# A change to a kernel

A Trainium2 kernel in Tile. Each change is traced through the code before it is run; then its result is given, and at the end why.

## The inputs

From the reference program:

~~~python
kernel_name = 'mk_gps_d1_gnn_r8_cc8d86'
~~~

The reference program's inputs, by name, type and shape:

~~~text
x: float32 [1250, 512]
src: int32 [41250]
dst: int32 [41250]
L0_gnn_lin_W: float32 [512, 512]
L0_gnn_lin_b: float32 [512]
L0_gnn_lin_a: float32 [512]
L0_gnn_conv_W1: float32 [2, 512, 512]
L0_gnn_conv_b1: float32 [2, 512]
L0_gnn_conv_a: float32 [2]
L0_gnn_conv_W2: float32 [2, 512, 512]
L0_gnn_conv_b2: float32 [2, 512]
L0_gnn_bn_gamma: float32 [2, 512]
L0_gnn_bn_beta: float32 [2, 512]
L0_mix_w_qkv: float32 [512, 1536]
L0_mix_w_out: float32 [512, 512]
L0_mix_b_out: float32 [512]
L0_mix_ln_scale: float32 [512]
L0_ffn_gfc1_w: float32 [512, 512]
L0_ffn_gfc1_b: float32 [512]
L0_ffn_gfc2_w: float32 [8, 512]
L0_ffn_gfc2_b: float32 [8]
L0_ffn_W1: float32 [256, 512]
L0_ffn_b1: float32 [256]
L0_ffn_W2: float32 [512, 256]
L0_ffn_b2: float32 [512]
L0_ffn_ln_g: float32 [512]
L0_ffn_ln_b: float32 [512]
L0_ffn_tv_W1: float32 [8, 256, 512]
L0_ffn_tv_b1: float32 [8, 256]
L0_ffn_tv_W2: float32 [8, 512, 256]
L0_ffn_tv_b2: float32 [8, 512]
L0_ffn_tv_ln_g: float32 [8, 512]
L0_ffn_tv_ln_b: float32 [8, 512]
~~~

## The kernel

This version passes the check below. Parts that the changes do not touch are left out, as marked.

~~~python
from contextlib import ExitStack
import concourse.bass as bass
import concourse.tile as tile
from concourse import mybir
from concourse.bass import ds
# ... lines 6 to 11 stand in the diff
ALU = mybir.AluOpType
AX = mybir.AxisListType
P = 128
N = 1250
D = 512
DT = D // P
NT = 10
FF = 256
FT = FF // P
NE = 8
HEADS = 8
HD = D // HEADS
LAYERS = 2
# ... lines 25 to 37 stand in the diff
_COLS = {}
def _col(name, n):
    _COLS[name] = (sum(c[1] for c in _COLS.values()), n)
for _name, _n in (
    ("lin_b", DT), ("lin_a", DT), ("b1", LAYERS * DT), ("b2", LAYERS * DT), ("gamma", LAYERS * DT),
    ("beta", LAYERS * DT), ("conv_a", LAYERS), ("g1b", DT), ("g2w", DT * NE), ("g2b", NE),
    ("fb1", FT), ("tvb1", FT * NE),
):
# ... lines 46 to 52 stand in the diff
    e_full: bass.AP,
    e_cols: bass.AP,
    e_tail: bass.AP,
    lin_w: bass.AP,
    conv_w1: bass.AP,
    conv_w2: bass.AP,
    w_qkv: bass.AP,
    w_out: bass.AP,
    g1_w: bass.AP,
    f_w1: bass.AP,
    f_w2: bass.AP,
    tv_w1: bass.AP,
    tv_w2: bass.AP,
    vec: bass.AP,
    g2b_col: bass.AP,
    b_out: bass.AP,
    ln_scale: bass.AP,
    rows9: bass.AP,
    out: bass.AP,
):
    nc = tc.nc
    const = ctx.enter_context(tc.tile_pool(name="const", bufs=1))
    xpool = ctx.enter_context(tc.tile_pool(name="xpool", bufs=1))
    wpool = ctx.enter_context(tc.tile_pool(name="wpool", bufs=4))
    tmp = ctx.enter_context(tc.tile_pool(name="tmp", bufs=2))
    small = ctx.enter_context(tc.tile_pool(name="small", bufs=3))
    psum = ctx.enter_context(tc.tile_pool(name="psum", bufs=8, space=bass.MemoryType.PSUM))
    def bank(dtype=F32):
        return psum.tile([P, 512], dtype, tag="bank", name="bank")
    def large(shape, dtype=F32, name="large"):
        return big.tile(shape, dtype, tag="big", name=name)
    def weight(src, name):
        w = wpool.tile([P, DT, D], F32, tag="w", name=name)
        nc.sync.dma_start(out=w, in_=src.rearrange("(c p) f -> p c f", p=P))
        return w
    eps = const.tile([P, 1], F32, name="eps")
    nc.vector.memset(eps, EPS)
    ident = const.tile([P, P], F32, name="ident")
    make_identity(nc, ident)
    def layer_norm_stats(src, n):
        st = small.tile([P, 6], F32, name="st")
        nc.vector.bn_stats(st[:n], src)
        mv = small.tile([P, 2], F32, name="mv")
        nc.vector.bn_aggr(mv[:n], st[:n])
        rs = small.tile([P, 2], F32, name="rs")
        nc.scalar.activation(rs[:n, 0:1], mv[:n, 1:2], AF.Sqrt, bias=eps[:n])
# ... lines 99 to 102 left out
    def to_features(dst, t, src, n):
        pt = bank()
        for c in range(DT):
            nc.tensor.transpose(pt[:, c * P:c * P + n], src[:, c * P:(c + 1) * P], ident[0:n, 0:n])
        nc.vector.tensor_copy(dst[:, :, t * P:t * P + n],
                              pt.rearrange("p (c n) -> p c n", c=DT)[:, :, 0:n])
    with tc.tile_pool(name="adj", bufs=1) as apool:
        adj = apool.tile([P, NT, N], F32, name="adj")
        with tc.tile_pool(name="early", bufs=1, side="right") as early:
            edges = early.tile([P, NB, 2, J], I32, name="edges")
# ... lines 113 to 118 left out
            x_sb = xpool.tile([P, NT, D], F32, name="x_sb")
# ... lines 120 to 125 left out
            wk = weight(w_qkv[:, D:2 * D], "wk")
            wv = weight(w_qkv[:, 2 * D:3 * D], "wv")
            wq = weight(w_qkv[:, 0:D], "wq")
            wo = weight(w_out, "wo")
            v_sb = const.tile([P, NVEC], F32, name="v_sb")
            nc.scalar.dma_start(out=v_sb, in_=vec)
            bo_bc = const.tile([P, D], F32, name="bo_bc")
            nc.scalar.dma_start(out=bo_bc, in_=b_out.to_broadcast([P, D]))
            ls_bc = const.tile([P, D], F32, name="ls_bc")
            nc.scalar.dma_start(out=ls_bc, in_=ln_scale.to_broadcast([P, D]))
            g2bc = const.tile([NE, 1], F32, name="g2bc")
            nc.scalar.dma_start(out=g2bc, in_=g2b_col)
            def v(name, i=0, n=1):
                at = _COLS[name][0] + i
                return v_sb[:, at:at + n]
            ident16 = early.tile([P, P], F16, name="ident16")
            nc.vector.tensor_copy(ident16, ident)
            zero16 = early.tile([P, 512], F16, name="zero16")
            nc.vector.memset(zero16, 0.0)
            node16 = early.tile([P, N], F16, name="node16")
            nc.gpsimd.iota(node16, pattern=[[1, N]], base=0, channel_multiplier=0,
                           allow_small_or_imprecise_dtypes=True)
            idx = early.tile([P, NB, 2, J], F32, name="idx")
            nc.vector.tensor_copy(idx, edges)
            ends = early.tile([P, 2, NB], F32, name="ends")
            nc.vector.tensor_reduce(ends[:, 0, :], idx[:, :, 1, :], AX.X, ALU.min)
            real = early.tile([P, NB, J], F32, name="real")
            nc.vector.scalar_tensor_tensor(real, idx[:, :, 1, :], float(N), idx[:, :, 1, :],
                                           op0=ALU.is_lt, op1=ALU.mult)
            nc.vector.tensor_reduce(ends[:, 1, :], real, AX.X, ALU.max)
            span = early.tile([NB, 2], F32, name="span")
            for k, op in ((0, ALU.min), (1, ALU.max)):
                pt = bank()
                nc.tensor.transpose(pt[0:NB, 0:P], ends[:, k, :], ident)
                nc.vector.tensor_reduce(span[:, k:k + 1], pt[0:NB, 0:P], AX.X, op)
            first = early.tile([NT, 2], F32, name="first")
            nc.gpsimd.iota(first[:, 0:1], pattern=[[0, 1]], base=0, channel_multiplier=P,
                           allow_small_or_imprecise_dtypes=True)
            nc.gpsimd.iota(first[:, 1:2], pattern=[[0, 1]], base=P - 1, channel_multiplier=P,
                           allow_small_or_imprecise_dtypes=True)
            count = early.tile([NT, NB], F32, name="count")
            nc.gpsimd.iota(count, pattern=[[1, NB]], base=0, channel_multiplier=0,
                           allow_small_or_imprecise_dtypes=True)
            lows, highs = bank(), bank()
            nc.tensor.transpose(lows[0:NT, 0:NB], span[:, 0:1].to_broadcast([NB, NT]), ident[0:NB, 0:NB])
            nc.tensor.transpose(highs[0:NT, 0:NB], span[:, 1:2].to_broadcast([NB, NT]), ident[0:NB, 0:NB])
            hit = early.tile([NT, 3, NB], F32, name="hit")
# ... lines 173 to 184 stand in the diff
            now = early.tile([P, 2, J], F32, name="now")
            oh_s = early.tile([P, J, N], F16, name="oh_s")
            oh_d = early.tile([P, J, P], F16, name="oh_d")
            for t in range(NT):
                n = rows(t)
                acc = [bank() for _ in range(3)]
                def at(s, acc=acc):
                    return acc[s // 4][:, (s % 4) * P:(s % 4 + 1) * P]
                for a in acc:
                    nc.tensor.matmul(a, zero16[:, 0:P], zero16, start=True, stop=False, skip_group_check=True)
                nc.tensor.matmul(at(t), ident16, ident16, start=False, stop=False, skip_group_check=True)
                _, (lo, hi) = nc.values_load_multi_w_load_instructions(
                    bounds_i[t:t + 1, 0:2], min_val=0, max_val=NB,
                    skip_runtime_bounds_check_because="both are counts of edge blocks, from 0 to NB",
                )
                with tc.For_i(lo, hi) as i:
                    i = nc.s_assert_within(i, 0, NB - 1, skip_runtime_bounds_check_because="the loop ends at NB at most")
                    nc.vector.tensor_copy(now, idx[:, ds(i, 1), :, :])
                    for j in range(J):
                        nc.vector.tensor_scalar(oh_s[:, j, :], node16, now[:, 0, j:j + 1], None, op0=ALU.is_equal)
                        nc.vector.tensor_scalar(oh_d[:, j, 0:n], node16[:, t * P:t * P + n], now[:, 1, j:j + 1],
                                                None, op0=ALU.is_equal)
                        for s in range(NT):
                            nc.tensor.matmul(at(s)[0:rows(s), 0:n], oh_s[:, j, s * P:s * P + rows(s)],
                                             oh_d[:, j, 0:n], start=False, stop=False, skip_group_check=True)
                for b, a in enumerate(acc):
                    nc.tensor.matmul(a, zero16[:, 0:P], zero16, start=False, stop=True, skip_group_check=True)
                    k = min(4, NT - 4 * b)
                    nc.vector.tensor_copy(adj[:, 4 * b:4 * b + k, t * P:t * P + n],
                                          a.rearrange("p (s d) -> p s d", s=4)[:, 0:k, 0:n])
        big = ctx.enter_context(tc.tile_pool(name="big", bufs=4, side="right"))
        xn_t = large([P, DT, N], name="xn_t")
        for t in range(NT):
            n = rows(t)
            rs = layer_norm_stats(x_sb[0:n, t, :], n)
            xn = tmp.tile([P, D], F32, tag="row", bufs=3, name="xn")
            nc.scalar.activation(xn[:n], x_sb[0:n, t, :], AF.Identity, bias=rs[:n, 1:2], scale=rs[:n, 0:1])
            to_features(xn_t, t, xn[:n], n)
        k_t = large([P, DT, N], name="k_t")
        k_z = const.tile([P, DT], F32, name="k_z")
        for f in range(DT):
            parts = []
            k_m = small.tile([P, 4], F32, name="k_m")
            for b, (c0, cn) in enumerate(CHUNKS):
                ps = bank()
# ... lines 230 to 235 left out
            k_s = small.tile([P, 3], F32, name="k_s")
            for b, (c0, cn) in enumerate(CHUNKS):
                nc.scalar.activation(k_t[:, f, c0:c0 + cn], parts[b][:, :cn], AF.Exp,
                                     bias=k_m[:, 3:4], accum_out=k_s[:, b:b + 1])
# ... lines 240 to 243 left out
        for t in range(NT):
            n = rows(t)
            pt = bank()
# ... lines 247 to 257 left out
        ctx_t = const.tile([P, DT, P], F32, name="ctx_t")
# ... lines 259 to 268 left out
        mixer = wpool.tile([P, DT, D], F32, tag="w", name="mixer")
# ... lines 270 to 273 left out
        q_t = large([P, DT, N], name="q_t")
# ... lines 275 to 280 left out
            q = tmp.tile([P, HEADS, HD], F32, tag="row", bufs=3, name="q")
            q_s = small.tile([P, 2, HEADS], F32, name="q_s")
# ... lines 283 to 298 left out
            m = tmp.tile([P, D], F32, tag="row", bufs=3, name="m")
# ... lines 300 to 304 left out
        def prelu(dst, ps, cn, bias, slope):
            u = tmp.tile([P, 512], F32, name="u")
            w = tmp.tile([P, 512], F32, name="w")
            nc.scalar.activation(u[:, :cn], ps[:, :cn], AF.Identity, bias=bias)
            nc.vector.tensor_scalar(w[:, :cn], u[:, :cn], 0.0, slope, op0=ALU.min, op1=ALU.mult)
            nc.vector.scalar_tensor_tensor(dst, u[:, :cn], 0.0, w[:, :cn], op0=ALU.max, op1=ALU.add)
        lw = weight(lin_w, "lw")
        h_t = large([P, DT, N], name="h_t")
# ... lines 313 to 344 left out
                st = small.tile([P, len(CHUNKS), 6], F32, name="bst")
# ... lines 346 to 353 left out
                mv = small.tile([P, 2], F32, name="bmv")
                nc.vector.bn_aggr(mv, st)
                sb = small.tile([P, 2], F32, name="bsb")
                nc.scalar.activation(sb[:, 0:1], mv[:, 1:2], AF.Sqrt, bias=eps)
                nc.vector.reciprocal(sb[:, 0:1], sb[:, 0:1])
                nc.vector.tensor_tensor(sb[:, 0:1], sb[:, 0:1], v("gamma", l * DT + f), ALU.mult)
                nc.vector.tensor_tensor(sb[:, 1:2], mv[:, 0:1], sb[:, 0:1], ALU.mult)
                nc.vector.tensor_tensor(sb[:, 1:2], v("beta", l * DT + f), sb[:, 1:2], ALU.subtract)
                nc.scalar.activation(h_t[:, f, :], h_t[:, f, :], AF.Relu, bias=sb[:, 1:2], scale=sb[:, 0:1])
    late = ctx.enter_context(tc.tile_pool(name="late", bufs=1))
    tvp = ctx.enter_context(tc.tile_pool(name="tvp", bufs=3))
    gw = weight(g1_w, "gw")
    r9 = late.tile([NE + 1, 3, D], F32, name="r9")
    nc.sync.dma_start(out=r9, in_=rows9)
    m1 = late.tile([P, DT, FF], F32, name="m1")
    nc.sync.dma_start(out=m1, in_=f_w1.rearrange("(c p) f -> p c f", p=P))
    m2 = late.tile([P, FT, D], F32, name="m2")
    nc.sync.dma_start(out=m2, in_=f_w2.rearrange("(c p) f -> p c f", p=P))
    mix9 = late.tile([NE + 1, P], F32, name="mix9")
    nc.vector.memset(mix9, 1.0 - NE * LN_MERGE)
    nc.vector.memset(mix9[0:NE, :], LN_MERGE)
    ln_g = late.tile([P, D], F32, name="ln_g")
    ln_b = late.tile([P, D], F32, name="ln_b")
    for dst, k in ((ln_g, 1), (ln_b, 2)):
        ps = bank()
        nc.tensor.matmul(ps, mix9, r9[:, k, :], start=True, stop=True)
        nc.scalar.copy(dst, ps)
    xn2 = large([P, NT, D], name="xn2")
    xn2_t = large([P, DT, N], name="xn2_t")
    for t in range(NT):
        n = rows(t)
        pt = bank()
# ... lines 386 to 388 left out
        rs = layer_norm_stats(x_sb[0:n, t, :], n)
# ... lines 390 to 392 left out
    gs = late.tile([P, DT, len(CHUNKS)], F32, name="gs")
    for f in range(DT):
        for b, (c0, cn) in enumerate(CHUNKS):
# ... lines 396 to 401 left out
    gm = late.tile([P, DT], F32, name="gm")
    nc.vector.tensor_reduce(gm, gs, AX.X, ALU.add)
    nc.vector.tensor_scalar(gm, gm, 1.0 / N, None, op0=ALU.mult)
    pg, pg9 = bank(), bank()
    for f in range(DT):
        nc.tensor.matmul(pg[:, 0:NE], gm[:, f:f + 1].to_broadcast([P, P]), v("g2w", f * NE, NE),
                         start=(f == 0), stop=(f == DT - 1))
    for f in range(DT):
        nc.tensor.matmul(pg9[0:NE, 0:P], v("g2w", f * NE, NE), gm[:, f:f + 1].to_broadcast([P, P]),
                         start=(f == 0), stop=(f == DT - 1))
    gate = late.tile([P, NE], F32, name="gate")
    nc.vector.tensor_tensor(gate, pg[:, 0:NE], v("g2b", 0, NE), ALU.add)
    gate9 = late.tile([NE + 1, P], F32, name="gate9")
    nc.vector.memset(gate9, 1.0)
    nc.vector.tensor_scalar(gate9[0:NE, :], pg9[0:NE, 0:P], g2bc, None, op0=ALU.add)
    for e in range(NE):
        t1 = tvp.tile([P, DT, FF], F32, name="t1")
        nc.sync.dma_start(out=t1, in_=tv_w1[e].rearrange("(c p) f -> p c f", p=P))
        nc.vector.scalar_tensor_tensor(m1.rearrange("p c f -> p (c f)"), t1.rearrange("p c f -> p (c f)"),
                                       gate[:, e:e + 1], m1.rearrange("p c f -> p (c f)"),
                                       op0=ALU.mult, op1=ALU.add)
        t2 = tvp.tile([P, FT, D], F32, name="t2")
        nc.sync.dma_start(out=t2, in_=tv_w2[e].rearrange("(c p) f -> p c f", p=P))
        nc.scalar.activation(t2, t2, AF.Copy, scale=gate[:, e:e + 1])
        nc.gpsimd.tensor_tensor(m2, m2, t2, ALU.add)
    mb = late.tile([P, FT, NE], F32, name="mb")
    for f in range(FT):
        nc.vector.tensor_tensor(mb[:, f, :], v("tvb1", f * NE, NE), gate, ALU.mult)
    mb1 = late.tile([P, FT], F32, name="mb1")
    nc.vector.tensor_reduce(mb1, mb, AX.X, ALU.add)
    nc.vector.tensor_tensor(mb1, mb1, v("fb1", 0, FT), ALU.add)
    a_t = large([P, FT, N], name="a_t")
    for f in range(FT):
        for c0, cn in CHUNKS:
            ps = bank()
            for c in range(DT):
                nc.tensor.matmul(ps[:, :cn], m1[:, c, f * P:(f + 1) * P], xn2_t[:, c, c0:c0 + cn],
                                 start=(c == 0), stop=(c == DT - 1))
            nc.scalar.activation(a_t[:, f, c0:c0 + cn], ps[:, :cn], AF.Relu, bias=mb1[:, f:f + 1])
    for t in range(NT):
        n = rows(t)
        ps = bank()
        nc.tensor.matmul(ps[:n], gate9[:, 0:n], r9[:, 0, :], start=True, stop=False)
        for f in range(FT):
            nc.tensor.matmul(ps[:n], a_t[:, f, t * P:t * P + n], m2[:, f, :], start=False, stop=(f == FT - 1))
        m = tmp.tile([P, D], F32, tag="row", bufs=3, name="m")
        nc.vector.tensor_tensor(m[:n], ps[:n], xn2[0:n, t, :], ALU.add)
        rs = layer_norm_stats(m[:n], n)
        nc.scalar.activation(m[:n], m[:n], AF.Identity, bias=rs[:n, 1:2], scale=rs[:n, 0:1])
# ... lines 451 to 456 stand in the diff
    return a.T
def kernel(**inputs):
    import numpy as np
    import concourse.bacc as bacc
    from concourse.bass_utils import run_bass_kernel_spmd
    g = {k: np.asarray(a) for k, a in inputs.items()}
    T = lambda a: np.ascontiguousarray(np.swapaxes(a, -1, -2))
    e = np.stack([g["src"], g["dst"]])
    full, rest = e[:, :NBF * EB], e[:, NBF * EB:]
    every = lambda a: np.broadcast_to(a.reshape(1, -1), (P, a.size))
    vec = {
        "lin_b": _feat(g["L0_gnn_lin_b"]), "lin_a": _feat(g["L0_gnn_lin_a"]),
        "b1": _feat(g["L0_gnn_conv_b1"]), "b2": _feat(g["L0_gnn_conv_b2"]),
        "gamma": _feat(g["L0_gnn_bn_gamma"]), "beta": _feat(g["L0_gnn_bn_beta"]),
        "conv_a": every(g["L0_gnn_conv_a"]), "g1b": _feat(g["L0_ffn_gfc1_b"]),
        "g2w": T(g["L0_ffn_gfc2_w"]).reshape(DT, P, NE).transpose(1, 0, 2).reshape(P, DT * NE),
        "g2b": every(g["L0_ffn_gfc2_b"]), "fb1": _feat(g["L0_ffn_b1"]),
        "tvb1": T(g["L0_ffn_tv_b1"]).reshape(FT, P, NE).transpose(1, 0, 2).reshape(P, FT * NE),
    }
    arrays = {
        "x": g["x"],
        "e_full": full.reshape(2, NBF, P, J).transpose(2, 1, 0, 3),
        "e_cols": rest[:, :RC * P].reshape(2, RC, P).transpose(2, 0, 1),
        "e_tail": rest[:, RC * P:].reshape(2, RR, 1).transpose(1, 0, 2),
        "lin_w": T(g["L0_gnn_lin_W"]),
        "conv_w1": T(g["L0_gnn_conv_W1"]), "conv_w2": T(g["L0_gnn_conv_W2"]),
        "w_qkv": g["L0_mix_w_qkv"], "w_out": g["L0_mix_w_out"],
        "g1_w": T(g["L0_ffn_gfc1_w"]),
        "f_w1": T(g["L0_ffn_W1"]), "f_w2": T(g["L0_ffn_W2"]),
        "tv_w1": T(g["L0_ffn_tv_W1"]), "tv_w2": T(g["L0_ffn_tv_W2"]),
        "vec": np.concatenate([vec[k] for k in _COLS], axis=1),
        "g2b_col": g["L0_ffn_gfc2_b"].reshape(NE, 1),
        "b_out": g["L0_mix_b_out"].reshape(1, D), "ln_scale": g["L0_mix_ln_scale"].reshape(1, D),
        "rows9": np.stack([
            np.concatenate([g["L0_ffn_tv_b2"], g["L0_ffn_b2"][None]]),
            np.concatenate([g["L0_ffn_tv_ln_g"], g["L0_ffn_ln_g"][None]]),
            np.concatenate([g["L0_ffn_tv_ln_b"], g["L0_ffn_ln_b"][None]]),
        ], axis=1),
    }
    arrays = {f"in_{k}": np.ascontiguousarray(a) for k, a in arrays.items()}
    nc = bacc.Bacc("TRN2", target_bir_lowering=False, num_devices=1)
    args = [nc.dram_tensor(k, a.shape, mybir.dt.from_np(a.dtype), kind="ExternalInput").ap()
            for k, a in arrays.items()]
    args.append(nc.dram_tensor("out", (N, D), F32, kind="ExternalOutput").ap())
    with tile.TileContext(nc) as tc:
# ... lines 502 to 504 left out
~~~

## The check

Each version is built for the chip and then run in the instruction-level simulator with its race detector on. The run must end, and the outputs must be finite and agree with the reference within bounds. A version can fail by a data race, a semaphore race, a deadlock, NaN or inf, wrong values, a read of memory that it has not written, or a refusal by the build. The simulator fills memory that was never written with NaN and refuses most reads of bytes that still belong to an earlier tile. Tile gives a tile its slot at its first write; tiles of one tag take their slots in the order in which the code first writes them, while other ready work may be reordered; a deadlock over slots is found when the kernel is built.

## Change 1, to the kernel above

~~~diff
--- before.py
+++ after.py
@@ -6,6 +6,7 @@
 from concourse.masks import make_identity
 from concourse._compat import with_exitstack
 F32 = mybir.dt.float32
+F32R = mybir.dt.float32r
 F16 = mybir.dt.float16
 I32 = mybir.dt.int32
 AF = mybir.ActivationFunctionType
@@ -25,13 +26,17 @@
 EPS = 1e-5
 LN_MERGE = 0.03
 EDGES = 41250
-J = 8
+J = 4
 EB = P * J
 NB = (EDGES + EB - 1) // EB
 NBF = EDGES // EB
 REST = EDGES - NBF * EB
 RC, RR = divmod(REST, P)
 FAR = 4096
+W = 24
+SHARED = 3
+BIG = 1024
+LATER = ((29, 418), (56, 834))
 CHUNKS = [(0, 418), (418, 416), (834, 416)]
 def rows(t):
     return min(P, N - t * P)
@@ -46,7 +51,7 @@
     _col(_name, _n)
 NVEC = sum(c[1] for c in _COLS.values())
 @with_exitstack
-def graph_block(
+def general_block(
     ctx: ExitStack,
     tc: tile.TileContext,
     x: bass.AP,
@@ -173,12 +178,12 @@
             nc.vector.tensor_scalar(hit[:, 0, :], lows[0:NT, 0:NB], first[:, 1:2], None, op0=ALU.is_le)
             nc.vector.scalar_tensor_tensor(hit[:, 0, :], highs[0:NT, 0:NB], first[:, 0:1], hit[:, 0, :],
                                            op0=ALU.is_ge, op1=ALU.mult)
-            nc.vector.scalar_tensor_tensor(hit[:, 1, :], hit[:, 0, :], -64.0, count, op0=ALU.mult, op1=ALU.add)
+            nc.vector.scalar_tensor_tensor(hit[:, 1, :], hit[:, 0, :], -128.0, count, op0=ALU.mult, op1=ALU.add)
             nc.vector.scalar_tensor_tensor(hit[:, 2, :], count, 1.0, hit[:, 0, :], op0=ALU.add, op1=ALU.mult)
             bounds = early.tile([NT, 2], F32, name="bounds")
             nc.vector.tensor_reduce(bounds[:, 0:1], hit[:, 1, :], AX.X, ALU.min)
             nc.vector.tensor_reduce(bounds[:, 1:2], hit[:, 2, :], AX.X, ALU.max)
-            nc.vector.scalar_tensor_tensor(bounds[:, 0:1], bounds[:, 0:1], 64.0, bounds[:, 1:2],
+            nc.vector.scalar_tensor_tensor(bounds[:, 0:1], bounds[:, 0:1], 128.0, bounds[:, 1:2],
                                            op0=ALU.add, op1=ALU.min)
             bounds_i = early.tile([NT, 2], I32, name="bounds_i")
             nc.vector.tensor_copy(bounds_i, bounds)
@@ -451,6 +456,611 @@
         nc.gpsimd.tensor_tensor(m[:n], m[:n], ln_g[:n], ALU.mult)
         nc.vector.tensor_tensor(m[:n], m[:n], x_sb[0:n, t, :], ALU.add)
         nc.sync.dma_start(out=out[t * P:t * P + n, :], in_=m[:n])
+@with_exitstack
+def usual_block(
+    ctx: ExitStack,
+    tc: tile.TileContext,
+    x: bass.AP,
+    e_full: bass.AP,
+    e_cols: bass.AP,
+    e_tail: bass.AP,
+    lin_w: bass.AP,
+    conv_w1: bass.AP,
+    conv_w2: bass.AP,
+    w_qkv: bass.AP,
+    w_out: bass.AP,
+    g1_w: bass.AP,
+    f_w1: bass.AP,
+    f_w2: bass.AP,
+    tv_w1: bass.AP,
+    tv_w2: bass.AP,
+    vec: bass.AP,
+    g2b_col: bass.AP,
+    b_out: bass.AP,
+    ln_scale: bass.AP,
+    rows9: bass.AP,
+    out: bass.AP,
+):
+    nc = tc.nc
+    const = ctx.enter_context(tc.tile_pool(name="const", bufs=1))
+    wpool = ctx.enter_context(tc.tile_pool(name="wpool", bufs=3))
+    tmp = ctx.enter_context(tc.tile_pool(name="tmp", bufs=2))
+    small = ctx.enter_context(tc.tile_pool(name="small", bufs=4))
+    psum = ctx.enter_context(tc.tile_pool(name="psum", bufs=8, space=bass.MemoryType.PSUM))
+    big = ctx.enter_context(tc.tile_pool(name="big", bufs=1))
+    def bank(dtype=F32):
+        return psum.tile([P, 512], dtype, tag="bank", name="bank")
+    def large(place, shape, dtype=F32, name="large"):
+        return big.tile(shape, dtype, tag=place, name=name)
+    def weight(src, name):
+        w = wpool.tile([P, DT, D], F32, tag="w", name=name)
+        nc.sync.dma_start(out=w, in_=src.rearrange("(c p) f -> p c f", p=P))
+        return w
+    def gemm(ps, cn, lhs, rhs, k=DT):
+        for c in range(k):
+            nc.tensor.matmul(ps[:, :cn], lhs(c), rhs(c), start=(c == 0), stop=(c == k - 1))
+    ident = const.tile([P, P], F32, name="ident")
+    make_identity(nc, ident)
+    eps = const.tile([P, 1], F32, name="eps")
+    nc.vector.memset(eps, EPS)
+    def spread(src, n):
+        st = small.tile([P, 6], F32, name="st")
+        nc.vector.bn_stats(st[:n], src)
+        mv = small.tile([P, 2], F32, name="mv")
+        nc.vector.bn_aggr(mv[:n], st[:n])
+        rs = small.tile([P, 2], F32, name="rs")
+        nc.scalar.activation(rs[:n, 0:1], mv[:n, 1:2], AF.Sqrt, bias=eps[:n])
+        return mv, rs
+    def inverse(mv, rs, n):
+        nc.vector.reciprocal(rs[:n, 0:1], rs[:n, 0:1])
+        nc.vector.scalar_tensor_tensor(rs[:n, 1:2], mv[:n, 0:1], -1.0, rs[:n, 0:1],
+                                       op0=ALU.mult, op1=ALU.mult)
+    def normal(dst, src, rs, n):
+        nc.scalar.activation(dst, src, AF.Identity, bias=rs[:n, 1:2], scale=rs[:n, 0:1])
+    def to_features(dst, t, src, n):
+        pt = bank()
+        for c in range(DT):
+            nc.tensor.transpose(pt[:, c * P:c * P + n], src[:, c * P:(c + 1) * P], ident[0:n, 0:n])
+        nc.scalar.copy(dst[:, :, t * P:t * P + n], pt.rearrange("p (c n) -> p c n", c=DT)[:, :, 0:n])
+    def prelu(dst, ps, cn, bias, slope):
+        u = tmp.tile([P, CHUNKS[0][1]], F32, tag="xt", bufs=4, name="u")
+        nc.scalar.activation(dst, ps[:, :cn], AF.Relu, bias=v(*bias))
+        nc.scalar.activation(u[:, :cn], ps[:, :cn], AF.Relu, bias=minus(*bias), scale=-1.0)
+        nc.vector.scalar_tensor_tensor(dst, u[:, :cn], minus(*slope), dst, op0=ALU.mult, op1=ALU.add)
+    flags = const.tile([1, 4], F32, name="flags")
+    unusual = const.tile([1, 1], I32, name="unusual")
+    graph = ctx.enter_context(ExitStack())
+    apool = graph.enter_context(tc.tile_pool(name="adj", bufs=1, side="right"))
+    count = ctx.enter_context(ExitStack())
+    early = count.enter_context(tc.tile_pool(name="early", bufs=1))
+    hot = count.enter_context(tc.tile_pool(name="hot", bufs=4))
+    v_sb = const.tile([P, NVEC], F32, name="v_sb")
+    nc.scalar.dma_start(out=v_sb, in_=vec)
+    def v(name, i=0, n=1):
+        at = _COLS[name][0] + i
+        return v_sb[:, at:at + n]
+    m_sb = const.tile([P, NVEC], F32, name="m_sb")
+    nc.gpsimd.tensor_scalar(m_sb, v_sb, -1.0, None, op0=ALU.mult)
+    def minus(name, i=0):
+        at = _COLS[name][0] + i
+        return m_sb[:, at:at + 1]
+    x_in = large("D", [P, NT, D], name="x_in")
+    def x_load(t):
+        n = rows(t)
+        nc.sync.dma_start(out=x_in[0:n, t, :], in_=x[t * P:t * P + n, :])
+    edges = early.tile([P, NB, 2, J], I32, name="edges")
+    nc.vector.memset(edges[:, NBF, :, :], FAR)
+    lw = wpool.tile([P, DT, D], F32, tag="w", name="lw")
+    def lw_load(f):
+        nc.sync.dma_start(out=lw[:, :, f * P:(f + 1) * P],
+                          in_=lin_w[:, f * P:(f + 1) * P].rearrange("(c p) f -> p c f", p=P))
+    for t in range(4):
+        x_load(t)
+    lw_load(0)
+    nc.sync.dma_start(out=edges[:, 0:NBF, :, :], in_=e_full)
+    if RC:
+        nc.sync.dma_start(out=edges[:, NBF, :, 0:RC], in_=e_cols)
+    if RR:
+        nc.sync.dma_start(out=edges[0:RR, NBF, :, RC:RC + 1], in_=e_tail)
+    for f in range(1, DT):
+        lw_load(f)
+    for t in range(4, NT):
+        x_load(t)
+    wk = weight(w_qkv[:, D:2 * D], "wk")
+    wv = weight(w_qkv[:, 2 * D:3 * D], "wv")
+    bo_bc = const.tile([P, D], F32, name="bo_bc")
+    nc.sync.dma_start(out=bo_bc, in_=b_out.to_broadcast([P, D]))
+    ls_bc = const.tile([P, D], F32, name="ls_bc")
+    nc.sync.dma_start(out=ls_bc, in_=ln_scale.to_broadcast([P, D]))
+    g2bc = const.tile([NE, 1], F32, name="g2bc")
+    nc.sync.dma_start(out=g2bc, in_=g2b_col)
+    count16 = early.tile([P, NT * W], F16, name="count16")
+    nc.gpsimd.iota(count16, pattern=[[1, NT * W]], base=0, channel_multiplier=0,
+                   allow_small_or_imprecise_dtypes=True)
+    ctx_t = const.tile([P, DT, P], F32, name="ctx_t")
+    nc.gpsimd.memset(ctx_t, 0.0)
+    adj_r = apool.tile([P, NT, N], F32R, name="adj")
+    adj = adj_r.bitcast(F32)
+    nc.gpsimd.memset(adj, 0.0)
+    for t in range(NT):
+        n = rows(t)
+        nc.gpsimd.tensor_copy(adj_r[0:n, t, t * P:t * P + n], ident[0:n, 0:n])
+    xn = large("A", [P, NT, D], name="xn")
+    xn_t = large("B", [P, DT, N], name="xn_t")
+    def x_tiles(ts):
+        for t in ts:
+            n = rows(t)
+            mv, rs = spread(x_in[0:n, t, :], n)
+            inverse(mv, rs, n)
+            normal(xn[0:n, t, :], x_in[0:n, t, :], rs, n)
+            to_features(xn_t, t, xn[0:n, t, :], n)
+    x_tiles(range(4))
+    e_d = early.tile([P, NB, J], F32, name="e_d")
+    nc.vector.tensor_copy(e_d, edges[:, :, 1, :])
+    ends = early.tile([P, 2, NB], F32, name="ends")
+    nc.vector.tensor_reduce(ends[:, 0, :], e_d, AX.X, ALU.min)
+    real = early.tile([P, NB, J], F32, name="real")
+    nc.vector.scalar_tensor_tensor(real, e_d, float(N), e_d, op0=ALU.is_lt, op1=ALU.mult)
+    nc.vector.tensor_reduce(ends[:, 1, :], real, AX.X, ALU.max)
+    span = early.tile([NB, 2], F32, name="span")
+    for k, op in ((0, ALU.min), (1, ALU.max)):
+        pt = bank()
+        nc.tensor.transpose(pt[0:NB, 0:P], ends[:, k, :], ident)
+        nc.vector.tensor_reduce(span[:, k:k + 1], pt[0:NB, 0:P], AX.X, op)
+    lows, highs = bank(), bank()
+    nc.tensor.transpose(lows[:, 0:NB], span[:, 0:1].to_broadcast([NB, P]), ident[0:NB, 0:NB])
+    nc.tensor.transpose(highs[:, 0:NB], span[:, 1:2].to_broadcast([NB, P]), ident[0:NB, 0:NB])
+    base = early.tile([P, NB], F32, name="base")
+    nc.vector.tensor_scalar(base, lows[:, 0:NB], float(N - W), None, op0=ALU.min)
+    base_i = early.tile([1, NB], I32, name="base_i")
+    nc.vector.tensor_copy(base_i, base[0:1, :])
+    lo = early.tile([1, NB], F32, name="lo")
+    nc.vector.tensor_copy(lo, lows[0:1, 0:NB])
+    test = early.tile([1, 4, NB], F32, name="test")
+    nc.vector.memset(test, 0.0)
+    nc.vector.tensor_tensor(test[:, 0, :], highs[0:1, 0:NB], base[0:1, :], ALU.subtract)
+    nc.vector.tensor_scalar(test[:, 0, :], test[:, 0, :], float(W), None, op0=ALU.is_ge)
+    nc.vector.tensor_tensor(test[:, 1, 0:NB - 1], highs[0:1, 0:NB - 1], lo[:, 1:NB], ALU.is_gt)
+    nc.vector.tensor_tensor(test[:, 2, 0:NB - SHARED], highs[0:1, 0:NB - SHARED], lo[:, SHARED:NB], ALU.is_ge)
+    for k, (b, node) in enumerate(LATER):
+        nc.vector.tensor_scalar(test[:, 3, k:k + 1], lo[:, b:b + 1], float(node), None, op0=ALU.is_lt)
+    nc.vector.tensor_reduce(flags[:, 0:1], test.rearrange("p a b -> p (a b)"), AX.X, ALU.max)
+    nc.vector.tensor_copy(unusual, flags[:, 0:1])
+    s_hi = early.tile([P, NB, J], I32, name="s_hi")
+    nc.vector.tensor_scalar(s_hi, edges[:, :, 0, :], 7, None, op0=ALU.logical_shift_right)
+    s_lo = early.tile([P, NB, J], F32, name="s_lo")
+    nc.vector.scalar_tensor_tensor(s_lo, s_hi, -float(P), edges[:, :, 0, :], op0=ALU.mult, op1=ALU.add)
+    key = e_d
+    nc.vector.tensor_tensor(key, e_d, base.unsqueeze(2).to_broadcast([P, NB, J]), ALU.subtract)
+    nc.vector.tensor_scalar(real, key, float(W), float(BIG), op0=ALU.is_ge, op1=ALU.mult)
+    nc.vector.tensor_tensor(key, key, real, ALU.add)
+    nc.vector.scalar_tensor_tensor(key, s_hi, float(W), key, op0=ALU.mult, op1=ALU.add)
+    held, state = [], {"block": 0, "due": 0.0, "at": []}
+    def ahead(share):
+        state["due"] += share
+        while state["block"] < min(NB, state["due"]):
+            b = state["block"]
+            state["block"] += 1
+            oh_s = hot.tile([P, J, P], F16, name="oh_s")
+            oh_k = hot.tile([P, J, NT * W], F16, name="oh_k")
+            for j in range(J):
+                nc.vector.tensor_scalar(oh_s[:, j, :], count16[:, 0:P], s_lo[:, b, j:j + 1], None,
+                                        op0=ALU.is_equal)
+                nc.vector.tensor_scalar(oh_k[:, j, :], count16, key[:, b, j:j + 1], None, op0=ALU.is_equal)
+            held.append((b, oh_s, oh_k))
+    def behind(keep=2):
+        while len(held) > keep:
+            b, oh_s, oh_k = held.pop(0)
+            if b % 16 == 0:
+                k = min(16, NB - b)
+                _, state["at"] = nc.values_load_multi_w_load_instructions(
+                    base_i[0:1, b:b + k], engines=[mybir.EngineType.DVE], min_val=0, max_val=N - W,
+                    skip_runtime_bounds_check_because="both ends are taken from 0 to N - W",
+                )
+            ps = bank()
+            for j in range(J):
+                nc.tensor.matmul(ps[:, 0:NT * W], oh_s[:, j, :], oh_k[:, j, :], start=(j == 0), stop=(j == J - 1))
+            at = ds(state["at"][b % 16], W)
+            nc.vector.tensor_tensor(adj_r[:, :, at], adj[:, :, at],
+                                    ps[:, 0:NT * W].rearrange("p (s d) -> p s d", s=NT), ALU.add)
+    PACE = 1.2
+    h_t = large("C", [P, DT, N], name="h_t")
+    for b, (c0, cn) in enumerate(CHUNKS):
+        for f in range(DT):
+            ps = bank()
+            gemm(ps, cn, lambda c: lw[:, c, f * P:(f + 1) * P], lambda c: xn_t[:, c, c0:c0 + cn])
+            if b == 0 and f == 0:
+                x_tiles(range(4, 7))
+            if b == 1 and f == 0:
+                x_tiles(range(7, NT))
+            if b or f > 1:
+                ahead(PACE)
+            prelu(h_t[:, f, c0:c0 + cn], ps, cn, ("lin_b", f), ("lin_a", f))
+            behind()
+    wo = weight(w_out, "wo")
+    kk = large("D", [P, NT * D], name="kk")
+    k_z = const.tile([P, DT], F32, name="k_z")
+    mixer = const.tile([P, DT, D], F32, name="mixer")
+    def k_rows(f):
+        return kk[:, f % 2 * N:(f % 2 + 1) * N]
+    def k_nodes(f):
+        return kk[:, 2 * N + f % 2 * NT * P:2 * N + (f % 2 + 1) * NT * P].rearrange("p (t k) -> p t k", t=NT)
+    def k_stage(f):
+        parts = []
+        k_m = small.tile([P, 4], F32, name="k_m")
+        for b, (c0, cn) in enumerate(CHUNKS):
+            ps = bank()
+            gemm(ps, cn, lambda c: wk[:, c, f * P:(f + 1) * P], lambda c: xn_t[:, c, c0:c0 + cn])
+            nc.vector.tensor_reduce(k_m[:, b:b + 1], ps[:, :cn], AX.X, ALU.max)
+            parts.append(ps)
+            if b < 2:
+                ahead(PACE)
+                behind()
+        nc.vector.tensor_reduce(k_m[:, 3:4], k_m[:, 0:3], AX.X, ALU.max, negate=True)
+        k_s = small.tile([P, 4], F32, name="k_s")
+        for b, (c0, cn) in enumerate(CHUNKS):
+            nc.scalar.activation(k_rows(f)[:, c0:c0 + cn], parts[b][:, :cn], AF.Exp,
+                                 bias=k_m[:, 3:4], accum_out=k_s[:, b:b + 1])
+        ahead(PACE)
+        behind()
+        nc.vector.tensor_reduce(k_s[:, 3:4], k_s[:, 0:3], AX.X, ALU.add)
+        nc.vector.tensor_scalar(k_s[:, 3:4], k_s[:, 3:4], float(N) * HD ** 0.5, None, op0=ALU.mult)
+        nc.vector.reciprocal(k_z[:, f:f + 1], k_s[:, 3:4])
+    def k_turn(f):
+        for t0 in (0, 4, 8):
+            pt = bank()
+            for t in range(t0, min(t0 + 4, NT)):
+                n = rows(t)
+                nc.tensor.transpose(pt[0:n, (t - t0) * P:(t - t0 + 1) * P], k_rows(f)[:, t * P:t * P + n], ident)
+            if t0 < 8:
+                nc.scalar.copy(k_nodes(f)[:, t0:t0 + 4, :], pt.rearrange("p (t k) -> p t k", t=4))
+            else:
+                for t in (8, 9):
+                    n = rows(t)
+                    nc.scalar.copy(k_nodes(f)[0:n, t, :], pt[0:n, (t - t0) * P:(t - t0 + 1) * P])
+    def k_gather(f):
+        ps = bank()
+        for c in range(DT):
+            for t in range(NT):
+                n = rows(t)
+                nc.tensor.matmul(ps[:, c * P:(c + 1) * P], xn[0:n, t, c * P:(c + 1) * P], k_nodes(f)[0:n, t, :],
+                                 start=(t == 0), stop=(t == NT - 1))
+            if c % 2:
+                ahead(1.5 * PACE)
+                behind()
+        g_t = tmp.tile([P, DT, P], F32, tag="xt", bufs=4, name="g_t")
+        nc.scalar.copy(g_t, ps.rearrange("p (c k) -> p c k", c=DT))
+        return g_t
+    def k_context(f, g_t):
+        ps = bank()
+        gemm(ps, P, lambda c: wv[:, c, f * P:(f + 1) * P], lambda c: g_t[:, c, :])
+        for r in (0, HD):
+            nc.vector.tensor_copy(ctx_t[r:r + HD, f, r:r + HD], ps[r:r + HD, r:r + HD])
+    def k_mixer(f):
+        ps = bank()
+        nc.tensor.matmul(ps, ctx_t[:, f, :], wo[:, f, :], start=True, stop=True)
+        nc.scalar.activation(mixer[:, f, :], ps, AF.Copy, scale=k_z[:, f:f + 1])
+    k_stage(0)
+    k_stage(1)
+    k_turn(0)
+    k_stage(2)
+    g_0 = k_gather(0)
+    k_turn(1)
+    k_stage(3)
+    w1 = weight(conv_w1[0], "w1")
+    k_context(0, g_0)
+    g_1 = k_gather(1)
+    k_turn(2)
+    k_mixer(0)
+    k_context(1, g_1)
+    g_2 = k_gather(2)
+    k_turn(3)
+    k_mixer(1)
+    k_context(2, g_2)
+    g_3 = k_gather(3)
+    k_mixer(2)
+    def y_stage(l, h_t, w1, places, between):
+        y_h = large(places[0], [P, NT, D], F32R, name="y_h")
+        y_l = large(places[1], [P, NT, D], F32R, name="y_l")
+        for t in range(NT):
+            n = rows(t)
+            ps = bank()
+            for c in range(DT):
+                nc.tensor.matmul(ps[:n], h_t[:, c, t * P:t * P + n], w1[:, c, :], start=(c == 0), stop=(c == DT - 1))
+            nc.scalar.copy(y_h[0:n, t, :], ps[:n])
+            nc.vector.tensor_tensor(y_l[0:n, t, :], ps[:n], y_h[0:n, t, :].bitcast(F32), ALU.subtract)
+            between(t)
+        return y_h, y_l
+    def z_stage(l, ys, place, between):
+        z_t = large(place, [P, DT, N], name="z_t")
+        for b, (c0, cn) in enumerate(CHUNKS):
+            for f in range(DT):
+                ps = bank()
+                for s in range(NT):
+                    n = rows(s)
+                    for y in ys:
+                        nc.tensor.matmul(ps[:, :cn], y[0:n, s, f * P:(f + 1) * P], adj_r[0:n, s, c0:c0 + cn],
+                                         start=(s == 0 and y is ys[0]), stop=(s == NT - 1 and y is ys[1]))
+                prelu(z_t[:, f, c0:c0 + cn], ps, cn, ("b1", l * DT + f), ("conv_a", l))
+                between(b * DT + f)
+        return z_t
+    def h_stage(l, z_t, w2, place, between):
+        h_t = large(place, [P, DT, N], name="h_t")
+        for f in range(DT):
+            st = small.tile([P, len(CHUNKS), 6], F32, name="bst")
+            for b, (c0, cn) in enumerate(CHUNKS):
+                ps = bank()
+                gemm(ps, cn, lambda c: w2[:, c, f * P:(f + 1) * P], lambda c: z_t[:, c, c0:c0 + cn])
+                nc.scalar.activation(h_t[:, f, c0:c0 + cn], ps[:, :cn], AF.Identity, bias=v("b2", l * DT + f))
+                nc.vector.bn_stats(st[:, b, :], h_t[:, f, c0:c0 + cn])
+                if b < 2:
+                    between(f * 3 + b)
+            mv = small.tile([P, 2], F32, name="bmv")
+            nc.vector.bn_aggr(mv, st)
+            sb = small.tile([P, 2], F32, name="bsb")
+            nc.scalar.activation(sb[:, 0:1], mv[:, 1:2], AF.Sqrt, bias=eps)
+            nc.vector.reciprocal(sb[:, 0:1], sb[:, 0:1])
+            nc.vector.tensor_tensor(sb[:, 0:1], sb[:, 0:1], v("gamma", l * DT + f), ALU.mult)
+            nc.vector.tensor_tensor(sb[:, 1:2], mv[:, 0:1], sb[:, 0:1], ALU.mult)
+            nc.vector.tensor_tensor(sb[:, 1:2], v("beta", l * DT + f), sb[:, 1:2], ALU.subtract)
+            for c0, cn in CHUNKS:
+                nc.scalar.activation(h_t[:, f, c0:c0 + cn], h_t[:, f, c0:c0 + cn], AF.Relu,
+                                     bias=sb[:, 1:2], scale=sb[:, 0:1])
+            between(f * 3 + 2)
+        return h_t
+    def with_blocks(t):
+        ahead(1.2 * PACE)
+        behind()
+        if t == 1:
+            k_context(3, g_3)
+        if t == 2:
+            k_mixer(3)
+    ys = y_stage(0, h_t, w1, ("A", "D"), with_blocks)
+    wq = weight(w_qkv[:, 0:D], "wq")
+    w2 = weight(conv_w2[0], "w2")
+    q_live, m_live = {}, {}
+    def q_first(t):
+        n = rows(t)
+        ps = bank()
+        for c in range(DT):
+            nc.tensor.matmul(ps[:n], xn_t[:, c, t * P:t * P + n], wq[:, c, :], start=(c == 0), stop=(c == DT - 1))
+        q = tmp.tile([P, HEADS, HD], F32, tag="row", bufs=3, name="q")
+        q_s = small.tile([P, 2, HEADS], F32, name="q_s")
+        heads = ps.rearrange("p (h d) -> p h d", h=HEADS)
+        nc.vector.tensor_reduce(q_s[:n, 0, :], heads[:n], AX.X, ALU.max)
+        nc.vector.tensor_tensor(q[:n], heads[:n], q_s[:n, 0, :].unsqueeze(2).to_broadcast([n, HEADS, HD]),
+                                ALU.subtract)
+        nc.scalar.activation(q[:n], q[:n], AF.Exp)
+        q_live[t] = q, q_s
+    def q_second(t):
+        n = rows(t)
+        q, q_s = q_live[t]
+        nc.vector.tensor_reduce(q_s[:n, 1, :], q[:n], AX.X, ALU.add)
+        nc.vector.reciprocal(q_s[:n, 1, :], q_s[:n, 1, :])
+        nc.vector.tensor_tensor(q[:n], q[:n], q_s[:n, 1, :].unsqueeze(2).to_broadcast([n, HEADS, HD]), ALU.mult)
+    def q_third(t):
+        q, _ = q_live.pop(t)
+        to_features(place["q_t"], t, q.rearrange("p h d -> p (h d)")[:rows(t)], rows(t))
+    def m_first(t):
+        n = rows(t)
+        q_t = place["q_t"]
+        ps = bank()
+        for h in range(DT):
+            nc.tensor.matmul(ps[:n], q_t[:, h, t * P:t * P + n], mixer[:, h, :], start=(h == 0), stop=(h == DT - 1))
+        xt = tmp.tile([P, D], F32, tag="xt", bufs=4, name="xt")
+        nc.sync.dma_start(out=xt[:n], in_=x[t * P:t * P + n, :])
+        m = tmp.tile([P, D], F32, tag="row", bufs=3, name="m")
+        nc.vector.tensor_tensor(m[:n], ps[:n], bo_bc[:n], ALU.add)
+        m_live[t] = (m, xt) + spread(m[:n], n)
+    def m_second(t):
+        n = rows(t)
+        m, xt, mv, rs = m_live.pop(t)
+        inverse(mv, rs, n)
+        normal(m[:n], m[:n], rs, n)
+        nc.gpsimd.tensor_tensor(m[:n], m[:n], ls_bc[:n], ALU.mult)
+        nc.gpsimd.tensor_tensor(place["x_sb"][0:n, t, :], xt[:n], m[:n], ALU.add)
+    place = {}
+    q_list = []
+    for t in range(NT + 2):
+        if t < NT:
+            q_list.append((q_first, t))
+        if 1 <= t <= NT:
+            q_list.append((q_second, t - 1))
+        if t >= 2:
+            q_list.append((q_third, t - 2))
+    def with_q(i):
+        if i < 4:
+            ahead((NB - state["due"]) / (4 - i))
+            behind(2 if i < 3 else 0)
+        if i == 3:
+            count.close()
+            more = ctx.enter_context(tc.tile_pool(name="more", bufs=1))
+            place["q_t"] = more.tile([P, DT, N], F32, name="q_t")
+        if i > 3:
+            for _ in range(4 if i < 11 else len(q_list)):
+                if q_list:
+                    step, t = q_list.pop(0)
+                    step(t)
+    z_t = z_stage(0, ys, "C", with_q)
+    place["x_sb"] = large("B", [P, NT, D], name="x_sb")
+    w1 = weight(conv_w1[1], "w1")
+    def with_mix(i):
+        if i < 9:
+            if i < 8:
+                m_first(i)
+            if i > 0:
+                m_second(i - 1)
+    h_t = h_stage(0, z_t, w2, "A", with_mix)
+    w2 = weight(conv_w2[1], "w2")
+    ys = y_stage(1, h_t, w1, ("C", "D"), lambda t: None)
+    z_t = z_stage(1, ys, "A", lambda i: None)
+    gw = weight(g1_w, "gw")
+    graph.close()
+    late = ctx.enter_context(tc.tile_pool(name="late", bufs=1, side="right"))
+    r9 = late.tile([NE + 1, 3, D], F32, name="r9")
+    nc.sync.dma_start(out=r9, in_=rows9)
+    m1 = late.tile([P, DT, FF], F32, name="m1")
+    nc.sync.dma_start(out=m1, in_=f_w1.rearrange("(c p) f -> p c f", p=P))
+    m2 = late.tile([P, FT, D], F32, name="m2")
+    nc.sync.dma_start(out=m2, in_=f_w2.rearrange("(c p) f -> p c f", p=P))
+    t1s, t2s = [], []
+    def tv_pair(tile_, e0, src, dst, inner):
+        for e in (e0, e0 + 1):
+            part = tile_[:, (e - e0) * 1024:(e - e0 + 1) * 1024]
+            part = part.rearrange("p (c f) -> p c f", f=inner)
+            nc.sync.dma_start(out=part, in_=src[e].rearrange("(c p) f -> p c f", p=P))
+            dst.append(part)
+    for e in (0, 2, 4):
+        tv_pair(late.tile([P, 2 * DT * FF], F32, name=f"t1_{e}"), e, tv_w1, t1s, FF)
+    mix9 = late.tile([NE + 1, P], F32, name="mix9")
+    nc.vector.memset(mix9, 1.0 - NE * LN_MERGE)
+    nc.vector.memset(mix9[0:NE, :], LN_MERGE)
+    ln_g = late.tile([P, D], F32, name="ln_g")
+    ln_b = late.tile([P, D], F32, name="ln_b")
+    x_sb = place["x_sb"]
+    def with_rest(i):
+        if i == 4:
+            for dst, k in ((ln_g, 1), (ln_b, 2)):
+                ps = bank()
+                nc.tensor.matmul(ps, mix9, r9[:, k, :], start=True, stop=True)
+                nc.scalar.copy(dst, ps)
+        if i == 10:
+            m_first(8)
+        if i == 11:
+            m_second(8)
+            m_first(9)
+            m_second(9)
+    h_t = h_stage(1, z_t, w2, "C", with_rest)
+    xn2 = large("A", [P, NT, D], name="xn2")
+    xn2_t = large("D", [P, DT, N], name="xn2_t")
+    turned, live = {}, {}
+    EARLY = 5
+    def turn(t, fs):
+        n = rows(t)
+        if t not in turned:
+            turned[t] = bank()
+        for f in fs:
+            nc.tensor.transpose(turned[t][0:n, f * P:(f + 1) * P], h_t[:, f, t * P:t * P + n], ident)
+    def add_up(t):
+        n = rows(t)
+        nc.vector.tensor_tensor(x_sb[0:n, t, :], x_sb[0:n, t, :], turned.pop(t)[0:n, :], ALU.add)
+        live[t] = spread(x_sb[0:n, t, :], n)
+    def settle(t):
+        n = rows(t)
+        mv, rs = live.pop(t)
+        inverse(mv, rs, n)
+        normal(xn2[0:n, t, :], x_sb[0:n, t, :], rs, n)
+        nc.gpsimd.tensor_tensor(x_sb[0:n, t, :], x_sb[0:n, t, :], ln_b[:n], ALU.add)
+    gs = late.tile([P, DT, len(CHUNKS)], F32, name="gs")
+    def gates(b):
+        c0, cn = CHUNKS[b]
+        for f in range(DT):
+            ps = bank()
+            gemm(ps, cn, lambda c: gw[:, c, f * P:(f + 1) * P], lambda c: xn2_t[:, c, c0:c0 + cn])
+            u = tmp.tile([P, CHUNKS[0][1]], F32, tag="xt", bufs=4, name="u")
+            nc.scalar.activation(u[:, :cn], ps[:, :cn], AF.Relu, bias=v("g1b", f), accum_out=gs[:, f, b:b + 1])
+    for t in range(EARLY):
+        turn(t, range(DT - 1))
+    for t in range(NT + 2):
+        if t < NT:
+            turn(t, range(DT - 1, DT) if t < EARLY else range(DT))
+            add_up(t)
+        if 1 <= t <= NT:
+            settle(t - 1)
+        if t >= 2:
+            to_features(xn2_t, t - 2, xn2[0:rows(t - 2), t - 2, :], rows(t - 2))
+        if t == 5:
+            gates(0)
+        if t == 8:
+            gates(1)
+    gates(2)
+    tv_pair(wpool.tile([P, 2 * DT * FF], F32, tag="w", name="t1_6"), 6, tv_w1, t1s, FF)
+    tv_pair(wpool.tile([P, 2 * FT * D], F32, tag="w", name="t2_0"), 0, tv_w2, t2s, D)
+    rest = big.tile([P, 4 * FT * D], F32, tag="C", name="rest")
+    tv_pair(rest[:, 0:2 * FT * D], 2, tv_w2, t2s, D)
+    tv_pair(rest[:, 2 * FT * D:4 * FT * D], 4, tv_w2, t2s, D)
+    tv_pair(wpool.tile([P, 2 * FT * D], F32, tag="w", name="t2_6"), 6, tv_w2, t2s, D)
+    gm = late.tile([P, DT], F32, name="gm")
+    nc.vector.tensor_reduce(gm, gs, AX.X, ALU.add)
+    nc.vector.tensor_scalar(gm, gm, 1.0 / N, None, op0=ALU.mult)
+    pg, pg9 = bank(), bank()
+    for f in range(DT):
+        nc.tensor.matmul(pg[:, 0:NE], gm[:, f:f + 1].to_broadcast([P, P]), v("g2w", f * NE, NE),
+                         start=(f == 0), stop=(f == DT - 1))
+    for f in range(DT):
+        nc.tensor.matmul(pg9[0:NE, 0:P], v("g2w", f * NE, NE), gm[:, f:f + 1].to_broadcast([P, P]),
+                         start=(f == 0), stop=(f == DT - 1))
+    gate = late.tile([P, NE], F32, name="gate")
+    nc.vector.tensor_tensor(gate, pg[:, 0:NE], v("g2b", 0, NE), ALU.add)
+    gate9 = late.tile([NE + 1, P], F32, name="gate9")
+    nc.gpsimd.memset(gate9, 1.0)
+    a_t = late.tile([P, FT, N], F32, name="a_t")
+    parts = [(f, b, bank()) for f in range(FT) for b in range(len(CHUNKS))]
+    for c in range(DT):
+        for e in range(NE):
+            nc.vector.scalar_tensor_tensor(m1[:, c, :], t1s[e][:, c, :], gate[:, e:e + 1], m1[:, c, :],
+                                           op0=ALU.mult, op1=ALU.add)
+        if c == 0:
+            nc.vector.tensor_scalar(gate9[0:NE, :], pg9[0:NE, 0:P], g2bc, None, op0=ALU.add)
+            mb = late.tile([P, FT, NE], F32, name="mb")
+            for f in range(FT):
+                nc.vector.tensor_tensor(mb[:, f, :], v("tvb1", f * NE, NE), gate, ALU.mult)
+            mb1 = late.tile([P, FT], F32, name="mb1")
+            nc.vector.tensor_reduce(mb1, mb, AX.X, ALU.add)
+            nc.vector.tensor_tensor(mb1, mb1, v("fb1", 0, FT), ALU.add)
+        for f, b, ps in parts:
+            c0, cn = CHUNKS[b]
+            nc.tensor.matmul(ps[:, :cn], m1[:, c, f * P:(f + 1) * P], xn2_t[:, c, c0:c0 + cn],
+                             start=(c == 0), stop=(c == DT - 1))
+            if c == DT - 1:
+                nc.scalar.activation(a_t[:, f, c0:c0 + cn], ps[:, :cn], AF.Relu, bias=mb1[:, f:f + 1])
+        if c == 0:
+            ps = bank()
+            nc.tensor.matmul(ps, gate9, r9[:, 0, :], start=True, stop=True)
+            b2m = late.tile([P, D], F32, name="b2m")
+            nc.scalar.copy(b2m, ps)
+            for t in range(NT):
+                n = rows(t)
+                nc.gpsimd.tensor_tensor(xn2[0:n, t, :], xn2[0:n, t, :], b2m[:n], ALU.add)
+    for f in range(FT):
+        for e in range(NE):
+            nc.vector.scalar_tensor_tensor(m2[:, f, :], t2s[e][:, f, :], gate[:, e:e + 1], m2[:, f, :],
+                                           op0=ALU.mult, op1=ALU.add)
+    last = {}
+    def out_first(t):
+        n = rows(t)
+        ps = bank()
+        for f in range(FT):
+            nc.tensor.matmul(ps[:n], a_t[:, f, t * P:t * P + n], m2[:, f, :], start=(f == 0), stop=(f == FT - 1))
+        m = tmp.tile([P, D], F32, tag="row", bufs=3, name="m")
+        nc.vector.tensor_tensor(m[:n], ps[:n], xn2[0:n, t, :], ALU.add)
+        last[t] = (m,) + spread(m[:n], n)
+    def out_second(t):
+        n = rows(t)
+        m, mv, rs = last[t]
+        inverse(mv, rs, n)
+        normal(m[:n], m[:n], rs, n)
+        where = nc.gpsimd if t < NT - 1 else nc.vector
+        where.tensor_tensor(m[:n], m[:n], ln_g[:n], ALU.mult)
+    def out_third(t):
+        n = rows(t)
+        m = last.pop(t)[0]
+        where = nc.gpsimd if t % 3 == 1 else nc.vector
+        where.tensor_tensor(m[:n], m[:n], x_sb[0:n, t, :], ALU.add)
+        nc.sync.dma_start(out=out[t * P:t * P + n, :], in_=m[:n])
+    for t in range(NT + 2):
+        if t < NT:
+            out_first(t)
+        if 1 <= t <= NT:
+            out_second(t - 1)
+        if t >= 2:
+            out_third(t - 2)
+    return nc.values_load(unusual, min_val=0, max_val=1,
+                          skip_runtime_bounds_check_because="it is the result of comparisons")
+def graph_block(tc, *args):
+    unusual = usual_block(tc, *args)
+    with tc.If(unusual > 0):
+        general_block(tc, *args)
 def _feat(a):
     import numpy as np
     a = np.asarray(a).reshape(-1, P)
~~~

### Trace

1. Hunks in order.
   - `F32R` is added.
   - `J` goes from 8 to 4, and `W`, `SHARED`, `BIG` and `LATER` are added.
   - `graph_block` is renamed `general_block`.
   - The sentinel 64 becomes 128 in two lines.
   - `usual_block` is new. Its pools are `const`, `wpool` (3), `tmp`, `small` (4), `psum` (8 banks), `big` (tags A to D), `adj` (right side), `early`, `hot` (4), then `more`, then `late` (right side).
   - A new `graph_block` runs `usual_block`, then `general_block` inside `tc.If(unusual > 0)`.

2. Constants.
   - EB = 512, NB = ceil(41250/512) = 81, NBF = 80, REST = 290, RC = 2, RR = 34.
   - The tail writes `edges[:, NBF, :, 0:2]` and `edges[0:34, NBF, :, 2:3]`, both within J = 4. The memset to `FAR` fills the remainder of that block first.
   - Can the sentinel 64 still serve with 81 blocks? It was replaced by 128, which exceeds 81. In the min, a hit gives count-128 and a miss gives count, so adding 128 recovers the lowest hit. This closes.

3. Tags of `big`, in write order.
   - A: `xn`, `y_h`(0), `h_t` of `h_stage(0)`, `z_t`(1), `xn2`. The last read of `xn` is `k_gather(3)`, ahead of `y_stage(0)`. `y_h`(0) ends with `z_stage(0)`, and `z_t`(1) ends with `h_stage(1)`.
   - B: `xn_t`, `x_sb`. `q_first` is the last reader of `xn_t`, and `with_q(11)` drains the whole list before `x_sb` is written.
   - C: `h_t`, `z_t`(0), `y_h`(1), `h_t`, `rest`. Each predecessor's last read comes earlier in the code; `turn` ends before `rest`.
   - D: `x_in`, `kk`, `y_l`, `y_l`, `xn2_t`. `kk` needs 2·1250 + 2·1280 = 5060 of 5120 columns.
   - No circular wait appears among them.

4. `wpool`, three slots.
   - Order: `lw`, `wk`, `wv`, `wo`, `w1`, `wq`, `w2`, `w1`, `w2`, `gw`, `t1_6`, `t2_0`, `t2_6`.
   - `wq` takes the slot of `wv`, whose last read is `k_context(3, g_3)` at t = 1 of `y_stage(0)`, before `wq` is written. `w2` follows `wo`, last read by `k_mixer(3)` at t = 2.
   - `t2_6` follows `gw`, whose last reader is `gates(2)`. All close.

5. `hot`, four slots per tag.
   - Before `with_q`, the due sum is 10·1.2 + 12·1.2 + 8·1.8 + 10·1.44 = 55.2. `with_q` then adds 25.8/4 = 6.45 per call, so up to 7 blocks join the 2 held.
   - Is that a slot deadlock, with nine blocks wanted and four slots? The matmuls that free block b need only its own one-hots, already written, plus a bank. No later-ordered bank stands between the two. Those matmuls are ready work and may be issued while the fifth write waits. The code order inside `oh_s` and `oh_k` is kept, so no cycle is shown.

6. PSUM.
   - At the end, `pg`, `pg9` and six `parts` take all 8 banks. The ninth bank, for `b2m`, needs a release: `pg` is finished by the `gate` add and `pg9` by the `gate9` line, and neither waits for the ninth.
   - In the turning phase, five banks of `turned` are held, with one each for features and gates on top. This closes.
   - In `k_gather`, four groups share a bank in disjoint columns. Each runs to its end before the next starts, so the Trainium skill's warning about two open groups does not bite.

7. Engines.
   - GpSimd ops (`m_sb`, `adj_r` copies, `ctx_t`, mixes) name only SBUF tiles. DMAs touch SBUF and DRAM.
   - `adj_r` is zeroed through `adj`, its F32 view, and then read as float32r by `z_stage`. Whether the builder objects to an unrounded producer is not stated by the Trainium skill, so that remains open.

8. SBUF, first phase, in padded bytes per partition (32-byte units).
   - `const`: 512 + five small tiles 160 + `v_sb` and `m_sb` 832 (NVEC = 104) + `bo_bc` and `ls_bc` 4096 + `ctx_t` 2048 + `mixer` 8192 = 15840.
   - `wpool`: 24576. `tmp`: xt 8192 + row 6144 = 14336. `small`: 384·4 = 1536. `big`: 4·20480 = 81920. Subtotal 138208.
   - `adj`: 50016. `early`: about 11392. `hot`: 4·(1024 + 1920) = 11776.
   - Total 211392. The Trainium skill's SBUF page gives 224 KiB less a 16 KiB scratch, 212992. The first phase fits with about 1600 left.

9. SBUF, last phase. `count.close()` frees `early` and `hot`, and `graph.close()` frees `adj`. What remains open?
   - `more = ctx.enter_context(tc.tile_pool(name="more", bufs=1))` hangs on `ctx`, not on `count` or `graph`. `q_t` holds 4·1250·4 = 20000 to the end of `usual_block`. The left side is therefore 158208.
   - `late`, right side: `r9` 6144, `m1` 4096, `m2` 4096, `t1_0`/`t1_2`/`t1_4` 24576, `mix9` 512, `ln_g` and `ln_b` 4096, `gs` 64, `gm` 32, `gate` 32, `gate9` 512, `a_t` 10016, `mb` 64, `mb1` 32, `b2m` 2048. Sum 56320.
   - 158208 + 56320 = 214528, against 212992: 1536 too many.

10. Does padding alone make that excess? Repeated without padding:
   - `const` 15724, `wpool` 24576, `tmp` 14336, `small` 224·4 = 896, `big` 81920, `more` 20000: 157452.
   - `late`: 6144 + 8192 + 24576 + 512 + 4096 + 48 + 16 + 32 + 512 + 10000 + 64 + 8 + 2048 = 56248.
   - Total 213700, still 708 over. The tiles of `late` have distinct names, so none share a slot under bufs=1. `a_t`, formerly a `big` tile, is now in `late`, and three pairs of `t1` are resident there.

11. Could the `general_block` part matter first? It is traced after `usual_block` returns and its stack closes, and its one-hot tiles shrink with J = 4. No growth there.

12. Weighing. The slot orders, banks and indices close. The space of the final phase does not: `more` stays open beside `late`, and both counts exceed the stated 208 KiB. This is independent of schedule and would be met while the kernel is built. The page calls 208 KiB approximate, and the margin is under 1 percent, so some doubt remains. The float32r producer question, if it bites, would also be a refusal. The forecast is a refusal by the build for lack of SBUF space.

Verdict before the run: the build refuses it (chance of passing: 38 in 100).

### Result

The version was refused by the build.

~~~text
ValueError: Not enough space for pool "late" with 55 kb per partition, max_allocated=0 in MemoryType.SB. There was 53.34375 kb per partition left
  Pool allocated at kernel.py:899
  line 1112, in kernel: graph_block(tc, *args)
  line 1061, in graph_block: unusual = usual_block(tc, *args)
~~~

## Trying a fix

Step 9 found this: its 56320 bytes for `late` are the message's 55 kb. The 53.34375 kb left are 54624 bytes, so 1696 must go. `b2m` takes 2048 and can use tag `xt` of `tmp`, idle after `gates(2)`; `q_t` cannot leave earlier.

~~~diff
--- before.py
+++ after.py
@@ -1018,5 +1018,5 @@
             ps = bank()
             nc.tensor.matmul(ps, gate9, r9[:, 0, :], start=True, stop=True)
-            b2m = late.tile([P, D], F32, name="b2m")
+            b2m = tmp.tile([P, D], F32, tag="xt", bufs=4, name="b2m")
             nc.scalar.copy(b2m, ps)
             for t in range(NT):
~~~

`late` falls to 54272 bytes, 352 below the space left. The `xt` slots already hold 2048 bytes, so `tmp` does not grow. The earlier `u` tiles release without needing `b2m`, and no later tile takes that tag, so no slot cycle arises. Faults that the space refusal may have hidden are the float32r view of `adj`, the burst of one-hot tiles in `with_q`, and the space of `general_block`. They leave moderate doubt. Chance of passing: 80 in 100.

The patched version passed the check.

The pass confirms that 54272 bytes fit in the room left and that the three doubts in the forecast stop neither the build nor the simulator; the patched version was not run on a chip. The patch cures the fault for the check. It gives up only the separate slot of `b2m`, which now waits for an earlier `xt` tile. "`q_t` cannot leave earlier" holds for pool `more` while `m_first(9)` follows the opening of `late`; `a_t` could still take the dead slot of `q_t`.

## Why change 1 failed

The deciding rule comes from the message: a pool must fit in what the open pools leave. Closing `graph` and `count` gives back `adj`, `early` and `hot`, but `more` is entered on `ctx`, so it stays open beside `late`. Before the change `q_t` and `a_t` were both tiles of `big`, sharing the slots of tag "big", so neither added space of its own.

On a chip. The build refuses this version, so no program exists and nothing reaches a chip.

The trace in hindsight. Step 9 decided it: `more` "hangs on `ctx`" and stays beside `late`. Its shortfall of 1536 rests on the page's approximate 212992; the message gives 1696, and the 160 bytes between are not explained by printed lines.

Step 11's "No growth there" does not hold for each tile: NB rises from 41 to 81, so `ends` goes from 328 to 648 bytes and `hit` from 492 to 972, though `oh_s` drops from 20000 to 10000.

The patched version keeps the `hot` order of step 5 and the float32r writes of step 7, so its pass settles both doubts for the build and the simulator.

To carry over. When a tile moves into a late pool, add up that pool with every pool still open at its place, looking at which exit stack each was entered on; a dead tile's slot in an open pool may hold the new one.
